# A change to a kernel

A Trainium2 kernel in Tile for eight cores. Each change is traced through the code before it is run; then its result is given, and at the end why.

## The inputs

From the reference program:

~~~python
kernel_name = 'mk_flamingo_gated_d1_seqx_r4_29505f'
~~~

The reference program's inputs, by name, type and shape, before any split over the cores:

~~~text
x: bfloat16 [8, 256, 512]
ctx_2048: bfloat16 [8, 256, 512]
g_xattn: bfloat16 [1]
g_ffn: bfloat16 [1]
L0_xattn_Wq: bfloat16 [256, 256]
L0_xattn_bq: bfloat16 [256]
L0_xattn_Wk: bfloat16 [256, 256]
L0_xattn_bk: bfloat16 [256]
L0_xattn_Wv: bfloat16 [256, 256]
L0_xattn_bv: bfloat16 [256]
L0_xattn_Wo: bfloat16 [256, 256]
L0_xattn_bo: bfloat16 [256]
L0_ffn_gate_w: bfloat16 [12, 512]
L0_ffn_w1: bfloat16 [12, 320, 512]
L0_ffn_w2: bfloat16 [12, 512, 320]
L0_ffn_w3: bfloat16 [12, 320, 512]
~~~

## The kernel

This version passes the check below. Lines that stand in the diff are not repeated here, as marked.

~~~python
# ... lines 1 to 5 stand in the diff
AF = mybir.ActivationFunctionType
ALU = mybir.AluOpType
PAIR = ("core_a", "core_b")
ALL = ("core_a", "core_b", "hbm")
CAP = 64
def input_shard_spec():
    return {
        "x": (ALL, None, None),
        "ctx_2048": (ALL, None, None),
        "L0_ffn_w1": (PAIR, None, "hbm"),
        "L0_ffn_w3": (PAIR, None, "hbm"),
        "L0_ffn_w2": (PAIR, "hbm", None),
    }
def kernel(tc, ins, outs):
    with tc.manual_schedule():
        body(tc, ins, outs)
def body(tc, ins, outs):
    nc = tc.nc
    pe, act, dve, pool, sp = nc.tensor, nc.scalar, nc.vector, nc.gpsimd, nc.sync
    from contextlib import ExitStack
    es = ExitStack()
    sb = es.enter_context(tc.sbuf_pool(name="sb", bufs=1))
    ps = es.enter_context(tc.psum_pool(name="ps", bufs=1))
    def T(shape, dt, name):
        return sb.tile(shape, dt, name=name)
    SA = ps.tile([128, 3, 512], f32, name="SA")
    SB = ps.tile([128, 3, 512], f32, name="SB")
    OB = ps.tile([128, 512], f32, name="OB")
    MB = ps.tile([128, 512], f32, name="MB")
    bank = [SA[:, 0, :], SA[:, 1, :], SA[:, 2, :], SB[:, 0, :], SB[:, 1, :], SB[:, 2, :], OB[:], MB[:]]
    hbank = [b.bitcast(bf16) for b in bank]
    ctx = T([128, 2, 512], bf16, "ctx")
    x = T([128, 2, 512], bf16, "x")
    Wk, Wq, Wv, Wo = [T([128, 2, 256], bf16, n) for n in ("Wk", "Wq", "Wv", "Wo")]
    rows = T([1, 3, 272], bf16, "rows")
    gts = T([128, 2], bf16, "gts")
    gate = T([12, 512], bf16, "gate")
    w1ab = T([128, 3, 2, 256], bf16, "w1ab")
    w3ab = T([128, 3, 2, 256], bf16, "w3ab")
    wc = T([128, 3, 256], bf16, "wc")
# ... lines 46 to 58 stand in the diff
        sp.dma_start(out=wc[0:64, j], in_=w1[j, 256:320, :])
# ... lines 60 to 93 stand in the diff
                pe.transpose(hbank[bk][:, cb * 256 + ob * 128:cb * 256 + ob * 128 + 128], src[:, ob, cb * 128:cb * 128 + 128], idn[:])
        return dst, hbank[bk][:, 0:512].rearrange("p (a b) -> p a b", a=2)
    Kt = [[T([128, 512], bf16, f"K{a}{p}") for p in range(2)] for a in range(2)]
    Qt = [[T([128, 512], bf16, f"Q{a}{p}") for p in range(2)] for a in range(2)]
    bqc = T([128, 4], f32, "bqc")
    xn1 = T([128, 2, 512], bf16, "xn1")
    def kproj(oc, p, bk, eng=None):
        o = 128 * oc + 16 * p
        for cb in range(2):
            pe.matmul(bank[bk], WkT[:, cb, o:o + 128], ctx[:, cb, :], start=(cb == 0), stop=(cb == 1))
        if eng is act:
            act.activation(Kt[oc][p][:], bank[bk], AF.Identity)
        else:
            dve.tensor_copy(Kt[oc][p][:], bank[bk])
    def qproj(oc, p, bk, eng=None):
        o = 128 * oc + 16 * p
        for cb in range(2):
            pe.matmul(bank[bk], WqT[:, cb, o:o + 128], xn1[:, cb, :], start=(cb == 0), stop=(cb == 1))
        c = oc * 2 + p
        if eng is act:
            act.activation(Qt[oc][p][:], bank[bk], AF.Identity, bias=bqc[:, c:c + 1])
        else:
# ... lines 116 to 139 stand in the diff
        for oc in range(2):
            for p in range(2):
                for sbp in range(2):
                    for i in range(4):
# ... lines 144 to 154 stand in the diff
                sblk = sbp * 2 + s
                pe.matmul(Sb[g % 2][:, u, s * 256:s * 256 + 256],
                          Kt[oc][p][32 * i:32 * i + 16, sblk * 128:sblk * 128 + 128],
# ... lines 158 to 193 stand in the diff
                    pe.matmul(bank[bk][:, s * 256:s * 256 + 256], ctx[:, cb, sblk * 128:sblk * 128 + 128], WvT[:, cb, :],
                              start=(cb == 0), stop=(cb == 1), skip_group_check=True)
            v = bank[bk].rearrange("p (s a q k) -> p s a q k", s=2, a=8, q=2)
            for q in range(2):
                dst = Vaug[:, hf * 2:hf * 2 + 2].rearrange("p s (a q) k -> p s a q k", q=2)[:, :, :, q, 16 * q:16 * q + 16]
                dve.tensor_copy(dst, v[:, :, :, q, :])
    mine = [T([128, 2048], bf16, f"mine{j}") for j in range(3)]
# ... lines 201 to 219 stand in the diff
    brow = T([1, 256], bf16, "brow")
# ... lines 221 to 232 stand in the diff
    def gate_prep():
# ... lines 234 to 373 stand in the diff
            for ob in range(2):
                pe.matmul(o, xn2[:, ob, hb * 128:hb * 128 + 128], P[j][:, ob].rearrange("p a b -> p (a b)"), start=(ob == 0), stop=(ob == 1), skip_group_check=True)
        for n, b in enumerate((b0, b1)):
            dst = XgT[j][:, 2 * n:2 * n + 2].rearrange("p a b c -> p (a b c)")
            if n == 0:
# ... lines 379 to 456 stand in the diff
~~~

## The check

Each version is built for the chip and then run in the instruction-level simulator with its race detector on. The run must end, and the outputs must be finite and agree with the reference within bounds. A version can fail by a data race, a semaphore race, a deadlock, NaN or inf, wrong values, a read of memory that it has not written, or a refusal by the build. The simulator fills memory that was never written with NaN and refuses most reads of bytes that still belong to an earlier tile. Tile gives a tile its slot at its first write; tiles of one tag take their slots in the order in which the code first writes them, while other ready work may be reordered; a deadlock over slots is found when the kernel is built. The race detector takes semaphore waits and drains, with what follows from them, as order. Queue order serves between TensorE's matmuls and transposes, except in the row-tile case below; on another engine it does not order a compute instruction's write after an earlier compute instruction's read, whatever the distance. It also counts as data races, when nothing orders them, two engines on one PSUM bank and 32-partition quadrant, reads included; two matmuls from different row tiles of one tiling mode into one bank and quadrant; and two Pool instructions in which different Q7 cores both read or both write the same 16 partitions, the cores being counted from each operand's start partition. A wait on an engine's compute instruction covers its earlier compute instructions. Most reads of SBUF or PSUM bytes last written under another tensor's name are refused, padding included.

## Change 1, to the kernel above

~~~diff
--- before.py
+++ after.py
@@ -1,5 +1,5 @@
 from concourse import mybir, bass
-from concourse.masks import make_identity
+from concourse.masks import make_identity, make_upper_triangular
 from concourse.libnrt import PhysicalAddress, logical_to_physical_core_id, get_dma_mask_from_physical
 bf16 = mybir.dt.bfloat16
 f32 = mybir.dt.float32
@@ -46,13 +46,13 @@
     w2r = T([128, 3, 2, 320], bf16, "w2r")
     def wsrc(n):
         return ins[n].rearrange("(a p) c -> p a c", p=128)
+    sp.dma_start(out=x[:], in_=ins["x"][0].rearrange("(a p) t -> p a t", p=128))
+    act.dma_start(out=Wk[:], in_=wsrc("L0_xattn_Wk"))
     sp.dma_start(out=ctx[:], in_=ins["ctx_2048"][0].rearrange("(a p) t -> p a t", p=128))
-    act.dma_start(out=x[:], in_=ins["x"][0].rearrange("(a p) t -> p a t", p=128))
-    sp.dma_start(out=Wk[:], in_=wsrc("L0_xattn_Wk"))
     act.dma_start(out=Wq[:], in_=wsrc("L0_xattn_Wq"))
+    sp.dma_start(out=rows[:, 0, 0:256], in_=ins["L0_xattn_bq"][:].unsqueeze(0))
     sp.dma_start(out=Wv[:], in_=wsrc("L0_xattn_Wv"))
     w1, w2, w3 = ins["L0_ffn_w1"], ins["L0_ffn_w2"], ins["L0_ffn_w3"]
-    sp.dma_start(out=rows[:, 0, 0:256], in_=ins["L0_xattn_bq"][:].unsqueeze(0))
     def wload(j):
         sp.dma_start(out=w1ab[:, j], in_=w1[j, 0:256, :].rearrange("(a p) h -> p a h", p=128))
         sp.dma_start(out=w3ab[:, j], in_=w3[j, 0:256, :].rearrange("(a p) h -> p a h", p=128))
@@ -60,34 +60,38 @@
         sp.dma_start(out=wc[64:128, j], in_=w3[j, 256:320, :])
         sp.dma_start(out=w2r[:, j], in_=w2[j].rearrange("(a p) f -> p a f", p=128))
     wload(0)
+    wload(1)
     sp.dma_start(out=gts[:, 0:1], in_=ins["g_xattn"][:].unsqueeze(0).broadcast_to([128, 1]))
     sp.dma_start(out=gts[:, 1:2], in_=ins["g_ffn"][:].unsqueeze(0).broadcast_to([128, 1]))
+    wload(2)
     sp.dma_start(out=rows[:, 1, 0:256], in_=ins["L0_xattn_bv"][:].unsqueeze(0))
     sp.dma_start(out=rows[:, 2, 0:256], in_=ins["L0_xattn_bo"][:].unsqueeze(0))
-    wload(1)
     sp.dma_start(out=Wo[:], in_=wsrc("L0_xattn_Wo"))
     for j in range(3):
         sp.dma_start(out=gate[4 * j:4 * j + 4, :], in_=ins["L0_ffn_gate_w"].rearrange("(k j) t -> j k t", j=3)[j])
-    wload(2)
+    ones = T([128, 512], bf16, "ones")
+    dve.memset(ones[:], 1.0)
     idn = T([128, 128], bf16, "idn")
     make_identity(nc, idn[:])
-    ones = T([128, 512], bf16, "ones")
-    dve.memset(ones[:], 1.0)
-    eps = T([128, 2], f32, "eps")
     mhalf = T([128, 2], f32, "mhalf")
-    dve.memset(mhalf[:], -0.5)
     WkT = T([128, 2, 272], bf16, "WkT")
     WqT = T([128, 2, 272], bf16, "WqT")
     WvT = T([128, 2, 256], bf16, "WvT")
-    dve.memset(rows[:, :, 256:272], 0.0)
+    oness = T([128, 2, 32], bf16, "oness")
+    Vaug = T([128, 4, 16, 32], bf16, "Vaug")
+    warm = T([128, 1], f32, "warm")
     dve.memset(WkT[:, :, 256:272], 0.0)
     dve.memset(WqT[:, :, 256:272], 0.0)
-    oness = T([128, 2, 32], bf16, "oness")
+    dve.memset(mhalf[:], -0.5)
+    dve.memset(rows[:, :, 256:272], 0.0)
     dve.memset(oness[:], 0.0)
     dve.memset(oness[:, 0, 0:16], 1.0)
     dve.memset(oness[:, 1, 16:32], 1.0)
-    Vaug = T([128, 4, 16, 32], bf16, "Vaug")
+    act.activation(warm[:], ones[:, 0:1], AF.Exp)
     pool.memset(Vaug[:], 0.0)
+    def spin(n, bk=6):
+        for _ in range(n):
+            pe.matmul(bank[bk], ones[:, 0:128], ones[:], start=True, stop=True, skip_group_check=True)
     def wtrans(src, bk, dst):
         for cb in range(2):
             for ob in range(2):
@@ -116,24 +120,30 @@
             dve.tensor_scalar(out=Qt[oc][p][:], in0=bank[bk], scalar1=bqc[:, c:c + 1], scalar2=None, op0=ALU.add)
     st1 = T([128, 2, 6], f32, "st1")
     mv1 = T([128, 2, 2], f32, "mv1")
+    eps = T([128, 2], f32, "eps")
     rs1 = T([128, 2], f32, "rs1")
-    d, s = wtrans(Wk, 0, WkT)
-    dve.tensor_copy(d[:, :, 0:256], s)
     for b in range(2):
         dve.bn_stats(st1[:, b, :], x[:, b, :])
+    for b in range(2):
         dve.bn_aggr(mv1[:, b, :], st1[:, b, :])
-    pool.tensor_scalar(out=eps[:], in0=mv1[:, :, 1], scalar1=1e-5, scalar2=None, op0=ALU.add)
+    dve.tensor_scalar(out=eps[:], in0=mv1[:, :, 1], scalar1=1e-5, scalar2=None, op0=ALU.add)
     pool.tensor_tensor(out=rs1[:], in0=eps[:], in1=mhalf[:], op=ALU.pow)
-    kproj(0, 0, 3, act)
-    d, s = wtrans(Wq, 1, WqT)
+    spin(9)
+    d, s = wtrans(Wk, 3, WkT)
     act.activation(d[:, :, 0:256], s, AF.Identity)
+    d, s = wtrans(Wq, 4, WqT)
+    act.activation(d[:, :, 0:256], s, AF.Identity)
+    kproj(0, 0, 5, act)
+    kproj(0, 1, 3, act)
+    wtrans(Wv, 7, WvT)
     for oc in range(2):
         for p in range(2):
             o = 128 * oc + 16 * p
-            pe.matmul(bank[7][:, oc * 2 + p:oc * 2 + p + 1], rows[0:1, 0, o:o + 128], ones[0:1, 0:1], start=True, stop=True, skip_group_check=True)
+            pe.matmul(bank[0][:, oc * 2 + p:oc * 2 + p + 1], rows[0:1, 0, o:o + 128], ones[0:1, 0:1], start=True, stop=True, skip_group_check=True)
+    dve.tensor_copy(bqc[:], bank[0][:, 0:4])
     for b in range(2):
         dve.tensor_scalar(out=xn1[:, b, :], in0=x[:, b, :], scalar1=mv1[:, b, 0:1], scalar2=rs1[:, b:b + 1], op0=ALU.subtract, op1=ALU.mult)
-    dve.tensor_copy(bqc[:], bank[7][:, 0:4])
+    spin(2)
     qproj(0, 0, 4, act)
     bus = []
     for th in range(2):
@@ -144,11 +154,12 @@
                         bus.append((th, oc, p, sbp, i))
     groups = [bus[a:a + 3] for a in range(0, len(bus), 3)]
     G = len(groups)
-    E = [T([128, 3, 512], bf16, f"E{i}") for i in range(3)]
+    NE = 4
+    E = [T([128, 3, 512], bf16, f"E{i}") for i in range(NE)]
     Sb = [SA, SB]
     attnT = T([128, 2, 512], bf16, "attnT")
-    osb = [T([128, 512], f32, f"osb{i}") for i in range(2)]
-    rec = [T([128, 256], f32, f"rec{i}") for i in range(2)]
+    osb = T([128, 512], f32, "osb")
+    rec = T([128, 256], f32, "rec")
     def scores(g):
         for s in range(2):
             for u, (th, oc, p, sbp, i) in enumerate(groups[g]):
@@ -158,36 +169,33 @@
                           Qt[oc][p][32 * i:32 * i + 16, th * 256:th * 256 + 256], start=True, stop=True, skip_group_check=True)
     def exps(g):
         n = len(groups[g])
-        act.activation(E[g % 3][:, 0:n, :], Sb[g % 2][:, 0:n, :], AF.Exp, scale=0.25)
-    def finish(th, oc, last):
-        k = oc
-        src = bank[6]
-        if not last:
-            dve.tensor_copy(osb[k][:], bank[6])
-            src = osb[k][:]
-        dve.reciprocal(rec[k][:], src[:, 256:512])
-        dve.tensor_tensor(out=attnT[:, oc, th * 256:th * 256 + 256], in0=src[:, 0:256], in1=rec[k][:], op=ALU.mult)
-    def pv(g):
-        segs = {}
-        for u, b in enumerate(groups[g]):
-            segs.setdefault((b[0], b[1]), []).append((u, b))
-        for (th, oc), lst in segs.items():
-            for s in range(2):
-                for kind in range(2):
-                    for u, (_, _, p, sbp, i) in lst:
-                        sblk = sbp * 2 + s
-                        first = p == 0 and sbp == 0 and s == 0 and kind == 0
-                        lhsT = Vaug[:, sblk, 8 * oc + 2 * i + p, :] if kind == 0 else oness[:, p, :]
-                        pe.matmul(bank[6][32 * i:32 * i + 32, kind * 256:kind * 256 + 256], lhsT,
-                                  E[g % 3][:, u, s * 256:s * 256 + 256], start=first, stop=True, skip_group_check=True)
-            last = lst[-1][1]
-            if last[2:] == (1, 1, 3):
-                finish(th, oc, th == 1 and oc == 1)
+        act.activation(E[g % NE][:, 0:n, :], Sb[g % 2][:, 0:n, :], AF.Exp, scale=0.25)
+    def finish(th, oc):
+        dve.tensor_copy(osb[:], bank[6])
+        dve.reciprocal(rec[:], osb[:, 256:512])
+        dve.tensor_tensor(out=attnT[:, oc, th * 256:th * 256 + 256], in0=osb[:, 0:256], in1=rec[:], op=ALU.mult)
+    def finish_piece(th, oc, q):
+        a = q * 128
+        dve.reciprocal(rec[:, a:a + 128], bank[6][:, 256 + a:384 + a])
+        dve.tensor_tensor(out=attnT[:, oc, th * 256 + a:th * 256 + a + 128], in0=bank[6][:, a:a + 128], in1=rec[:, a:a + 128], op=ALU.mult)
+    def pv(bt):
+        for s in range(2):
+            for kind in range(2):
+                for n in range(4 * bt, 4 * bt + 4):
+                    th, oc, p, sbp, i = bus[n]
+                    g, u = n // 3, n % 3
+                    sblk = sbp * 2 + s
+                    first = p == 0 and sbp == 0 and s == 0 and kind == 0
+                    lhsT = Vaug[:, sblk, 8 * oc + 2 * i + p, :] if kind == 0 else oness[:, p, :]
+                    pe.matmul(bank[6][32 * i:32 * i + 32, kind * 256:kind * 256 + 256], lhsT,
+                              E[g % NE][:, u, s * 256:s * 256 + 256], start=first, stop=True, skip_group_check=True)
+        if bt % 4 == 3 and bt < 15:
+            th, oc = bus[4 * bt][0:2]
+            finish(th, oc)
     def vproj():
-        d, s = wtrans(Wv, 7, WvT)
-        dve.tensor_copy(d[:], s)
+        dve.tensor_copy(WvT[:], hbank[7][:, 0:512].rearrange("p (a b) -> p a b", a=2))
         for hf in range(2):
-            bk = 2 if hf == 0 else 5
+            bk = 6 + hf
             for s in range(2):
                 for cb in range(2):
                     sblk = hf * 2 + s
@@ -201,19 +209,19 @@
     every = [T([128, 8, 2048], bf16, f"every{j}") for j in range(3)]
     for j in range(3):
         pool.memset(mine[j][64:128, 1792:2048], 0.0)
-    def wt13(j, hc):
+    def wt13(j, hc, bk):
         hs = slice(hc * 128, hc * 128 + 128)
         for n, src in enumerate((w1ab[:, j, 0, hs], w3ab[:, j, 0, hs], w1ab[:, j, 1, hs], w3ab[:, j, 1, hs], wc[:, j, hs])):
-            pe.transpose(hbank[7][:, n * 128:n * 128 + 128], src, idn[:])
-        dve.tensor_copy(mine[j][:, hc * 640:hc * 640 + 640], hbank[7][:, 0:640])
-    def wt2(j):
+            pe.transpose(hbank[bk][:, n * 128:n * 128 + 128], src, idn[:])
+        dve.tensor_copy(mine[j][:, hc * 640:hc * 640 + 640], hbank[bk][:, 0:640])
+    def wt2(j, bk):
         for c in range(2):
             for hb in range(2):
-                pe.transpose(hbank[7][:, c * 256 + hb * 128:c * 256 + hb * 128 + 128], w2r[:, j, hb, c * 128:c * 128 + 128], idn[:])
+                pe.transpose(hbank[bk][:, c * 256 + hb * 128:c * 256 + hb * 128 + 128], w2r[:, j, hb, c * 128:c * 128 + 128], idn[:])
         for hb in range(2):
-            pe.transpose(hbank[7][0:64, 512 + hb * 128:512 + hb * 128 + 128], w2r[:, j, hb, 256:320], idn[:])
-        dve.tensor_copy(mine[j][:, 1280:1792], hbank[7][:, 0:512])
-        dve.tensor_copy(mine[j][0:64, 1792:2048], hbank[7][0:64, 512:768])
+            pe.transpose(hbank[bk][0:64, 512 + hb * 128:512 + hb * 128 + 128], w2r[:, j, hb, 256:320], idn[:])
+        dve.tensor_copy(mine[j][:, 1280:1792], hbank[bk][:, 0:512])
+        dve.tensor_copy(mine[j][0:64, 1792:2048], hbank[bk][0:64, 512:768])
     tg = T([128, 2], f32, "tg")
     WoT = T([128, 2, 256], bf16, "WoT")
     bvc = T([128, 2], bf16, "bvc")
@@ -221,12 +229,14 @@
     gateT = T([128, 4, 12], bf16, "gateT")
     gsum = T([128, 12], f32, "gsum")
     def wo_prep():
+        act.activation(tg[:], gts[:], AF.Tanh)
         d, s = wtrans(Wo, 7, WoT)
         dve.tensor_scalar(out=d[:], in0=s, scalar1=tg[:, 0:1], scalar2=None, op0=ALU.mult)
     def bias_prep():
         for cb in range(2):
             pe.matmul(bank[7][:, 256 + cb:257 + cb], rows[0:1, 1, cb * 128:cb * 128 + 128], ones[0:1, 0:1], start=True, stop=True, skip_group_check=True)
         dve.tensor_copy(bvc[:], bank[7][:, 256:258])
+    def bias_prep2():
         for cb in range(2):
             pe.matmul(bank[7][0:1, 0:256], bvc[:, cb:cb + 1], WoT[:, cb, :], start=(cb == 0), stop=(cb == 1), skip_group_check=True)
         dve.scalar_tensor_tensor(out=brow[:], in0=rows[0:1, 2, 0:256], scalar=tg[0:1, 0:1], in1=bank[7][0:1, 0:256], op0=ALU.mult, op1=ALU.add)
@@ -234,140 +244,169 @@
         for tb in range(4):
             pe.transpose(hbank[7][:, tb * 12:tb * 12 + 12], gate[:, tb * 128:tb * 128 + 128], idn[0:12, 0:12])
         dve.tensor_copy(gateT[:].rearrange("p a b -> p (a b)"), hbank[7][:, 0:48])
+    def gate_prep2():
         for tb in range(4):
             pe.matmul(bank[7][:, 256:268], ones[:, 0:128], gateT[:, tb, :], start=(tb == 0), stop=(tb == 3), skip_group_check=True)
         dve.tensor_copy(gsum[:], bank[7][:, 256:268])
     x1 = T([128, 2, 512], f32, "x1")
     x1T = T([128, 4, 256], bf16, "x1T")
     st2 = T([128, 2, 2, 6], f32, "st2")
-    def x1_half(th, bk):
+    def x1_mm(th, bk, ob, cbs, rest):
         ts = slice(th * 256, th * 256 + 256)
+        o = bank[bk][:, ob * 256:ob * 256 + 256]
+        if rest:
+            pe.matmul(o, idn[:], x[:, ob, ts], start=(ob == 0), stop=False, skip_group_check=True)
+            pe.matmul(o, brow[0:1, ob * 128:ob * 128 + 128], ones[0:1, 0:256], start=False, stop=False, skip_group_check=True)
+        for cb in cbs:
+            pe.matmul(o, WoT[:, cb, ob * 128:ob * 128 + 128], attnT[:, cb, ts], start=False, stop=True, skip_group_check=True)
+    def x1_stats(th, bk, ob):
+        dve.bn_stats(st2[:, ob, th, :], bank[bk][:, ob * 256:ob * 256 + 256])
+    def x1t_mm(th, bk, tl, cbs, rest):
+        tb = th * 2 + tl
+        tsl = slice(tb * 128, tb * 128 + 128)
+        o = bank[bk][:, tl * 256:tl * 256 + 256]
+        if rest:
+            pe.matmul(o, ones[0:1, 0:128], brow[:], start=(tl == 0), stop=False, skip_group_check=True)
+            for ob in range(2):
+                pe.matmul(o[:, ob * 128:ob * 128 + 128], x[:, ob, tsl], idn[:], start=False, stop=False, skip_group_check=True)
+        for cb in cbs:
+            pe.matmul(o, attnT[:, cb, tsl], WoT[:, cb, :], start=False, stop=True, skip_group_check=True)
+    def x1a():
         for ob in range(2):
-            o = bank[bk][:, ob * 256:ob * 256 + 256]
-            for cb in range(2):
-                pe.matmul(o, WoT[:, cb, ob * 128:ob * 128 + 128], attnT[:, cb, ts], start=(cb == 0), stop=False, skip_group_check=True)
-            pe.matmul(o, idn[:], x[:, ob, ts], start=False, stop=False, skip_group_check=True)
-            pe.matmul(o, brow[0:1, ob * 128:ob * 128 + 128], ones[0:1, 0:256], start=False, stop=True, skip_group_check=True)
+            x1_mm(0, 7, ob, (), True)
+    def x1b():
         for ob in range(2):
-            dve.bn_stats(st2[:, ob, th, :], bank[bk][:, ob * 256:ob * 256 + 256])
-        dve.tensor_copy(x1[:, :, ts], bank[bk].rearrange("p (a b) -> p a b", a=2))
-    def x1t_half(th, bk, eng):
+            x1_mm(0, 7, ob, (0, 1), False)
+        for ob in range(2):
+            x1_stats(0, 7, ob)
+        dve.tensor_copy(x1[:, :, 0:256], bank[7].rearrange("p (a b) -> p a b", a=2))
+    def x1ta():
         for tl in range(2):
-            tb = th * 2 + tl
-            tsl = slice(tb * 128, tb * 128 + 128)
-            o = bank[bk][:, tl * 256:tl * 256 + 256]
-            for cb in range(2):
-                pe.matmul(o, attnT[:, cb, tsl], WoT[:, cb, :], start=(cb == 0), stop=False, skip_group_check=True)
-            pe.matmul(o, ones[0:1, 0:128], brow[:], start=False, stop=False, skip_group_check=True)
-            for ob in range(2):
-                pe.matmul(o[:, ob * 128:ob * 128 + 128], x[:, ob, tsl], idn[:], start=False, stop=True, skip_group_check=True)
-        dst = x1T[:, th * 2:th * 2 + 2, :].rearrange("p a b -> p (a b)")
-        if eng is act:
-            act.activation(dst, bank[bk], AF.Identity)
-        else:
-            dve.tensor_copy(dst, bank[bk])
+            x1t_mm(0, 7, tl, (), True)
+    def x1tb():
+        for tl in range(2):
+            x1t_mm(0, 7, tl, (0, 1), False)
+        dve.tensor_copy(x1T[:, 0:2, :].rearrange("p a b -> p (a b)"), bank[7])
     iota1 = T([128, 2, 4, CAP], bf16, "iota1")
     pool.iota(iota1[:], [[0, 2], [0, 4], [1, CAP]], base=1, channel_multiplier=0, allow_small_or_imprecise_dtypes=True)
     tri = T([128, 128], bf16, "tri")
-    from concourse.masks import make_upper_triangular
     make_upper_triangular(nc, tri[:], val=1.0, diag=True)
     gat = [T([128, 8, 512], bf16, f"gat{i}") for i in range(2)]
     H = [T([128, 2, 3, CAP], bf16, f"H{i}") for i in range(6)]
     for i in range(6):
         pool.memset(H[i][64:128, :, 2, :], 0.0)
-    act.activation(tg[:], gts[:], AF.Tanh)
     cc_cm = tc.collective(replica_groups=[list(range(8))], shared_outs=[e[:] for e in every], sems=3)
     cc = cc_cm.__enter__()
     incs = []
     def bcast(j):
         incs.append(cc.remote_dma_broadcast_einops(every[j][:], mine[j][:], remote_sem=cc.sems[j], repeat="R p f -> S p R f"))
-    def wunit(j, n):
+    def wu(j, n, bk=7):
         if n < 2:
-            wt13(j, n)
+            wt13(j, n, bk)
         else:
-            wt2(j)
+            wt2(j, bk)
             bcast(j)
-    bg = {}
-    seq = [lambda: kproj(1, 0, 7), lambda: qproj(1, 0, 7), lambda: wunit(0, 0), lambda: wunit(0, 1), lambda: wunit(0, 2),
-           lambda: kproj(1, 1, 7), lambda: qproj(1, 1, 7),
-           lambda: wunit(1, 0), lambda: wunit(1, 1), lambda: wunit(1, 2),
-           lambda: wunit(2, 0), lambda: wunit(2, 1), lambda: wunit(2, 2),
-           wo_prep, bias_prep, gate_prep, lambda: x1_half(0, 7), lambda: x1t_half(0, 7, dve)]
+    bg = {
+        0: [lambda: vproj(), lambda: qproj(0, 1, 5)],
+        1: [lambda: wu(0, 0), lambda: wu(0, 1, 6)],
+        2: [lambda: wu(0, 2)],
+        3: [lambda: kproj(1, 0, 7)], 4: [lambda: qproj(1, 0, 7)],
+        5: [lambda: kproj(1, 1, 7)], 6: [lambda: qproj(1, 1, 7)],
+        7: [lambda: wu(1, 0)], 8: [lambda: wu(1, 1)], 9: [lambda: wu(1, 2)],
+        10: [lambda: wu(2, 0)], 11: [lambda: wu(2, 1)], 12: [lambda: wu(2, 2)],
+        13: [wo_prep, bias_prep], 14: [gate_prep], 15: [bias_prep2, gate_prep2],
+        16: [x1a], 17: [x1b], 18: [x1ta], 19: [x1tb],
+    }
     scores(0)
-    vproj()
-    kproj(0, 1, 7)
-    qproj(0, 1, 7)
+    nb_done = 0
     for g in range(G):
         exps(g)
+        if g == 0:
+            for f in bg[0]:
+                f()
+            scores(1)
+            continue
         if g + 1 < G:
             scores(g + 1)
-        if g < len(seq):
-            seq[g]()
-        pv(g)
+        while nb_done < 16 and 4 * nb_done + 3 <= 3 * g - 1:
+            pv(nb_done)
+            nb_done += 1
+        for f in bg.get(g, []):
+            f()
+    scr = T([128, 1], f32, "scr")
+    act.activation(scr[:], tg[:, 0:1], AF.Silu)
+    for ob in range(2):
+        x1_mm(1, 4, ob, (0,), True)
+    for tl in range(2):
+        x1t_mm(1, 5, tl, (0,), True)
+    while nb_done < 16:
+        pv(nb_done)
+        nb_done += 1
     pool.memset(gat[0][:], 0.0)
     pool.memset(gat[1][:], 0.0)
-    scr = T([128, 1], f32, "scr")
-    act.activation(scr[:], tg[:, 0:1], AF.Silu)
-    x1_half(1, 0)
-    x1t_half(1, 1, act)
+    def logits(tb):
+        for ob in range(2):
+            pe.matmul(bank[2][:, ob * 16:ob * 16 + 12], x1T[:, tb, ob * 128:ob * 128 + 128], gateT[:, tb, :], start=(tb == 0 and ob == 0), stop=True, skip_group_check=True)
+    logits(0)
+    logits(1)
+    finish_piece(1, 1, 0)
+    finish_piece(1, 1, 1)
+    spin(3, 0)
+    x1t_mm(1, 5, 0, (1,), False)
+    act.activation(x1T[:, 2, :], bank[5][:, 0:256], AF.Identity)
+    spin(1, 0)
+    for ob in range(2):
+        x1_mm(1, 4, ob, (1,), False)
+    x1t_mm(1, 5, 1, (1,), False)
+    act.activation(x1T[:, 3, :], bank[5][:, 256:512], AF.Identity)
+    logits(2)
+    logits(3)
     mv2 = T([128, 2, 2], f32, "mv2")
     rs2 = T([128, 2], f32, "rs2")
     ve2 = T([128, 2], f32, "ve2")
     nm = T([128, 2], f32, "nm")
     nb = T([128, 2], f32, "nb")
-    for ob in range(2):
-        dve.bn_aggr(mv2[:, ob, :], st2[:, ob, :, :].rearrange("p a b -> p (a b)"))
-    pool.tensor_scalar(out=ve2[:], in0=mv2[:, :, 1], scalar1=1e-5, scalar2=None, op0=ALU.add)
-    pool.tensor_tensor(out=rs2[:], in0=ve2[:], in1=mhalf[:], op=ALU.pow)
-    dve.tensor_scalar(out=nm[:], in0=mv2[:, :, 0], scalar1=-1.0, scalar2=None, op0=ALU.mult)
-    for ob in range(2):
-        for tb in range(4):
-            pe.matmul(bank[2][:, ob * 16:ob * 16 + 12], x1T[:, tb, ob * 128:ob * 128 + 128], gateT[:, tb, :], start=(tb == 0), stop=(tb == 3), skip_group_check=True)
     lt = T([128, 2, 12], f32, "lt")
     top = T([128, 2, 8], f32, "top")
     M = T([128, 2, 12], bf16, "M")
     M1 = T([128, 2, 12], f32, "M1")
     for ob in range(2):
+        x1_stats(1, 4, ob)
+    for ob in range(2):
+        dve.bn_aggr(mv2[:, ob, :], st2[:, ob, :, :].rearrange("p a b -> p (a b)"))
+    dve.tensor_scalar(out=ve2[:], in0=mv2[:, :, 1], scalar1=1e-5, scalar2=None, op0=ALU.add)
+    pool.tensor_tensor(out=rs2[:], in0=ve2[:], in1=mhalf[:], op=ALU.pow)
+    dve.tensor_scalar(out=nm[:], in0=mv2[:, :, 0], scalar1=-1.0, scalar2=None, op0=ALU.mult)
+    for ob in range(2):
         dve.scalar_tensor_tensor(out=lt[:, ob, :], in0=gsum[:], scalar=nm[:, ob:ob + 1], in1=bank[2][:, ob * 16:ob * 16 + 12], op0=ALU.mult, op1=ALU.add)
+    for ob in range(2):
         dve.max(top[:, ob, :], lt[:, ob, :])
     dve.tensor_tensor(out=M[:], in0=lt[:], in1=top[:, :, 1:2].broadcast_to([128, 2, 12]), op=ALU.is_ge)
+    spin(4, 0)
     pe.matmul(bank[3][:, 0:12], tri[:], M[:, 0, :], start=True, stop=True, skip_group_check=True)
     pe.matmul(bank[3][:, 12:24], tri[:], M[:, 1, :], start=True, stop=False, skip_group_check=True)
     pe.matmul(bank[3][:, 12:24], ones[:, 0:128], M[:, 0, :], start=False, stop=True, skip_group_check=True)
+    spin(3, 0)
     PM = T([128, 2, 12], bf16, "PM")
     dve.tensor_tensor(out=PM[:], in0=bank[3][:, 0:24].rearrange("p (a b) -> p a b", a=2), in1=M[:], op=ALU.mult)
     dve.tensor_tensor(out=nb[:], in0=nm[:], in1=rs2[:], op=ALU.mult)
     xn2 = T([128, 2, 512], bf16, "xn2")
-    act.activation(xn2[:, 0, :], x1[:, 0, :], AF.Identity, bias=nb[:, 0:1], scale=rs2[:, 0:1])
-    act.activation(xn2[:, 1, :], x1[:, 1, :], AF.Identity, bias=nb[:, 1:2], scale=rs2[:, 1:2])
-    P = [T([128, 2, 4, CAP], bf16, f"P{j}") for j in range(3)]
+    x1p = bank[4].rearrange("p (a b) -> p a b", a=2)
+    pool.tensor_scalar(out=xn2[:, 1, 0:256], in0=x1[:, 1, 0:256], scalar1=mv2[:, 1, 0:1], scalar2=rs2[:, 1:2], op0=ALU.subtract, op1=ALU.mult)
+    act.activation(xn2[:, 0, 0:256], x1[:, 0, 0:256], AF.Identity, bias=nb[:, 0:1], scale=rs2[:, 0:1])
+    act.activation(xn2[:, 0, 256:512], x1p[:, 0, :], AF.Identity, bias=nb[:, 0:1], scale=rs2[:, 0:1])
+    act.activation(xn2[:, 1, 256:512], x1p[:, 1, :], AF.Identity, bias=nb[:, 1:2], scale=rs2[:, 1:2])
     def carve(t, n, shape_pat, **kw):
         flat = t[:] if len(t.shape) == 2 else t[:].rearrange({3: "p a b -> p (a b)", 4: "p a b c -> p (a b c)"}[len(t.shape)])
         return [flat[:, a * n:(a + 1) * n].rearrange(shape_pat, **kw) for a in range(flat.shape[1] // n)]
+    P = [t[:].rearrange("p (a b c) -> p a b c", a=2, b=4) for t in (Kt[0][0], Kt[0][1], Kt[1][0])]
     Pw = carve(w1ab, 512, "p (a b c) -> p a b c", a=2, b=4)
-    for j in range(3):
-        dve.tensor_tensor(out=P[j][:], in0=iota1[:], in1=PM[:, :, 4 * j:4 * j + 4].unsqueeze(3).broadcast_to([128, 2, 4, CAP]), op=ALU.is_equal)
-    dd = T([128, 2], f32, "dd")
-    tt = T([128, 2], f32, "tt")
-    lo = T([128, 2], f32, "lo")
-    hi = T([128, 2], f32, "hi")
-    cw = T([128, 2, 12], f32, "cw")
-    cwb = T([128, 2, 12], bf16, "cwb")
-    dve.tensor_tensor(out=dd[:], in0=top[:, :, 0], in1=top[:, :, 1], op=ALU.subtract)
-    dve.tensor_tensor(out=dd[:], in0=dd[:], in1=rs2[:], op=ALU.mult)
-    act.activation(tt[:], dd[:], AF.Tanh, scale=0.5)
-    dve.tensor_scalar(out=hi[:], in0=tt[:], scalar1=tg[:, 1:2], scalar2=None, op0=ALU.mult)
-    dve.tensor_scalar(out=lo[:], in0=tt[:], scalar1=-0.5, scalar2=0.5, op0=ALU.mult, op1=ALU.add)
-    dve.tensor_scalar(out=lo[:], in0=lo[:], scalar1=tg[:, 1:2], scalar2=None, op0=ALU.mult)
-    for ob in range(2):
-        dve.tensor_scalar(out=M1[:, ob, :], in0=lt[:, ob, :], scalar1=top[:, ob, 0:1], scalar2=hi[:, ob:ob + 1], op0=ALU.is_ge, op1=ALU.mult)
-        dve.scalar_tensor_tensor(out=cwb[:, ob, :], in0=M[:, ob, :], scalar=lo[:, ob:ob + 1], in1=M1[:, ob, :], op0=ALU.mult, op1=ALU.add)
     PwT = carve(w3ab, 256, "p (a b) -> p a b", a=2)
     XgT = (carve(Vaug, 1024, "p (a b c) -> p a b c", a=4, b=4) + carve(E[2], 1024, "p (a b c) -> p a b c", a=4, b=4))[:3]
     Yt = [E[i // 3][:, i % 3, :] for i in range(6)]
-    for j in range(3):
-        cc.wait_inc(cc.sems[j], incs[j], acquire=[every[j][:]])
-    cc_cm.__exit__(None, None, None)
+    fin = [t[:].rearrange("p (a b) -> p a b", a=2) for t in (Qt[0][0], Qt[0][1])]
+    def onehot(j):
+        dve.tensor_tensor(out=P[j], in0=iota1[:], in1=PM[:, :, 4 * j:4 * j + 4].unsqueeze(3).broadcast_to([128, 2, 4, CAP]), op=ALU.is_equal)
     def dispatch(j, b0, b1):
         for hb in range(4):
             o = bank[b0 if hb < 2 else b1][:, (hb % 2) * 256:(hb % 2) * 256 + 256]
@@ -379,78 +418,121 @@
                 dve.tensor_copy(dst, bank[b])
             else:
                 act.activation(dst, bank[b], AF.Identity)
+    dd = T([128, 2], f32, "dd")
+    tt = T([128, 2], f32, "tt")
+    lo = T([128, 2], f32, "lo")
+    hi = T([128, 2], f32, "hi")
+    cwb = T([128, 2, 12], bf16, "cwb")
+    def cweights():
+        dve.tensor_scalar(out=hi[:], in0=tt[:], scalar1=tg[:, 1:2], scalar2=None, op0=ALU.mult)
+        dve.tensor_scalar(out=lo[:], in0=tt[:], scalar1=-0.5, scalar2=0.5, op0=ALU.mult, op1=ALU.add)
+        dve.tensor_scalar(out=lo[:], in0=lo[:], scalar1=tg[:, 1:2], scalar2=None, op0=ALU.mult)
+        for ob in range(2):
+            dve.tensor_scalar(out=M1[:, ob, :], in0=lt[:, ob, :], scalar1=top[:, ob, 0:1], scalar2=hi[:, ob:ob + 1], op0=ALU.is_ge, op1=ALU.mult)
+            dve.scalar_tensor_tensor(out=cwb[:, ob, :], in0=M[:, ob, :], scalar=lo[:, ob:ob + 1], in1=M1[:, ob, :], op0=ALU.mult, op1=ALU.add)
     Sa = [T([128, 2, 3, CAP], bf16, f"Sa{i}") for i in range(2)]
     def stage1(pr, bx, by):
         j, q = pr // 2, pr % 2
         X = bank[bx][:, 0:384].rearrange("p (e c s) -> p e c s", e=2, c=3)
         Yb = bank[by][:, 0:256].rearrange("p (e c s) -> p e c s", e=2, c=2)
-        for e in range(2):
-            k = 2 * q + e
-            for n in range(5):
+        for n in (0, 2, 4, 1, 3):
+            for e in range(2):
+                k = 2 * q + e
                 o = (X[:, e, 0], Yb[:, e, 0], X[:, e, 1], Yb[:, e, 1], X[:, e, 2])[n]
                 for hb in range(4):
                     c0 = (hb % 2) * 640 + n * 128
                     pe.matmul(o, every[j][:, 2 * k + hb // 2, c0:c0 + 128], XgT[j][:, hb, k, :], start=(hb == 0), stop=(hb == 3), skip_group_check=True)
         S = Sa[pr % 2]
         act.activation(S[:], X, AF.Silu)
+        dve.tensor_tensor(out=H[pr][0:64, :, 2, :], in0=S[0:64, :, 2, :], in1=X[64:128, :, 2, :], op=ALU.mult)
         dve.tensor_tensor(out=H[pr][:, :, 0:2, :], in0=S[:, :, 0:2, :], in1=Yb, op=ALU.mult)
-        dve.tensor_tensor(out=H[pr][0:64, :, 2, :], in0=S[0:64, :, 2, :], in1=X[64:128, :, 2, :], op=ALU.mult)
-    def stage2(pr, bk):
-        j, q = pr // 2, pr % 2
-        for c in range(3):
-            for e in range(2):
-                k = 2 * q + e
-                pe.matmul(bank[bk][64 * e:64 * e + 64, :], H[pr][:, e, c, :], every[j][:, 2 * k:2 * k + 2, 1280 + c * 256:1536 + c * 256],
-                          start=(c == 0), stop=(c == 2), skip_group_check=True)
-        if pr % 2:
-            act.activation(Yt[pr], bank[bk], AF.Identity)
+    def stage2(j, hf, bk, eng):
+        for q in range(2):
+            pr = 2 * j + q
+            for c in range(3):
+                for e in range(2):
+                    k = 2 * q + e
+                    pe.matmul(bank[bk][64 * e:64 * e + 64, q * 256:q * 256 + 256], H[pr][:, e, c, :], every[j][:, 2 * k + hf, 1280 + c * 256:1536 + c * 256],
+                              start=(c == 0), stop=(c == 2), skip_group_check=True)
+        y = Yt[hf * 3 + j]
+        if eng is act:
+            act.activation(y, bank[bk], AF.Identity)
         else:
-            dve.tensor_copy(Yt[pr], bank[bk])
-    def pwt(j):
-        dve.tensor_tensor(out=Pw[j], in0=P[j][:], in1=cwb[:, :, 4 * j:4 * j + 4].unsqueeze(3).broadcast_to([128, 2, 4, CAP]), op=ALU.mult)
+            dve.tensor_copy(y, bank[bk])
+    def pw(j):
+        pool.tensor_tensor(out=Pw[j], in0=P[j], in1=cwb[:, :, 4 * j:4 * j + 4].unsqueeze(3).broadcast_to([128, 2, 4, CAP]), op=ALU.mult)
+    def pwt(j, bk):
         v = Pw[j].rearrange("p o (q e) s -> p o q (e s)", q=2)
         for q in range(2):
             for ob in range(2):
-                pe.transpose(hbank[2][:, (q * 2 + ob) * 128:(q * 2 + ob) * 128 + 128], v[:, ob, q, :], idn[:])
+                pe.transpose(hbank[bk][:, (q * 2 + ob) * 128:(q * 2 + ob) * 128 + 128], v[:, ob, q, :], idn[:])
         for q in range(2):
-            dve.tensor_copy(PwT[2 * j + q].rearrange("p a b -> p (a b)"), hbank[2][:, q * 256:q * 256 + 256])
-    def combine(pr):
-        for ob in range(2):
-            pe.matmul(bank[6 + ob], PwT[pr][:, ob, :], Yt[pr], start=(pr == 0), stop=(pr == 5), skip_group_check=True)
+            dve.tensor_copy(PwT[2 * j + q].rearrange("p a b -> p (a b)"), hbank[bk][:, q * 256:q * 256 + 256])
+    def combine(j, hf, bk):
+        for q in range(2):
+            pr = 2 * j + q
+            for ob in range(2):
+                pe.matmul(bank[bk][:, ob * 256:ob * 256 + 256], PwT[pr][:, ob, :], Yt[hf * 3 + j][:, q * 256:q * 256 + 256],
+                          start=(pr == 0 and ob == 0), stop=True, skip_group_check=True)
+    onehot(0)
+    dispatch(0, 0, 1)
+    onehot(1)
+    dve.tensor_tensor(out=dd[:], in0=top[:, :, 0], in1=top[:, :, 1], op=ALU.subtract)
+    dve.tensor_tensor(out=dd[:], in0=dd[:], in1=rs2[:], op=ALU.mult)
+    act.activation(tt[:], dd[:], AF.Tanh, scale=0.5)
+    onehot(2)
+    cweights()
     for j in range(3):
-        dispatch(j, 0, 1)
-    for pr in range(6):
-        if pr % 2 == 0:
-            pwt(pr // 2)
-        stage1(pr, 3 if pr % 2 == 0 else 0, 4 if pr % 2 == 0 else 1)
-        if pr >= 1:
-            stage2(pr - 1, 5)
-        if pr >= 2:
-            combine(pr - 2)
-    stage2(5, 5)
-    combine(4)
-    combine(5)
-    fin = [T([128, 512], bf16, f"fin{i}") for i in range(2)]
-    for ob in range(2):
-        dve.tensor_tensor(out=fin[ob][:], in0=bank[6 + ob], in1=x1[:, ob, :], op=ALU.add)
+        pw(j)
+    for j in range(3):
+        cc.wait_inc(cc.sems[j], incs[j], acquire=[every[j][:]])
+    cc_cm.__exit__(None, None, None)
+    dispatch(1, 2, 3)
+    dve.tensor_copy(x1[:, :, 256:512], x1p)
+    stage1(0, 5, 6)
+    dispatch(2, 0, 1)
+    stage1(1, 7, 4)
+    stage1(2, 5, 6)
+    pwt(0, 2)
+    stage1(3, 7, 4)
+    pwt(1, 3)
+    stage1(4, 5, 6)
+    pwt(2, 2)
+    stage1(5, 7, 4)
+    stage2(0, 0, 0, dve)
+    stage2(1, 0, 1, act)
+    stage2(2, 0, 2, dve)
+    combine(0, 0, 3)
+    combine(1, 0, 3)
+    stage2(0, 1, 0, act)
+    combine(2, 0, 3)
+    dve.tensor_tensor(out=fin[0], in0=bank[3].rearrange("p (a b) -> p a b", a=2), in1=x1[:, :, 0:256], op=ALU.add)
+    stage2(1, 1, 1, act)
+    stage2(2, 1, 2, dve)
+    combine(0, 1, 5)
+    combine(1, 1, 5)
+    combine(2, 1, 5)
+    dve.tensor_tensor(out=fin[1], in0=bank[5].rearrange("p (a b) -> p a b", a=2), in1=x1[:, :, 256:512], op=ALU.add)
     with tc.collective(replica_groups=[list(range(8))], shared_outs=[t[:] for t in gat], sems=2) as gc:
-        for arm in tc.SwitchCoreId([mybir.EngineType.Pool], n=256):
-            me = arm.logical % 8
-            p0 = logical_to_physical_core_id(arm.logical - me, arm.node_id_4, trn_type="TRN2")
-            pa = PhysicalAddress.from_phys(p0)
-            m = get_dma_mask_from_physical(int(arm) % 128, p0)
-            for i in range(2):
+        for i in range(2):
+            for arm in tc.SwitchCoreId([mybir.EngineType.Pool], n=256):
+                me = arm.logical % 8
+                p0 = logical_to_physical_core_id(arm.logical - me, arm.node_id_4, trn_type="TRN2")
+                pa = PhysicalAddress.from_phys(p0)
+                m = get_dma_mask_from_physical(int(arm) % 128, p0)
                 gc.remote_dma_fused([bass.RemoteDMATransfer(
-                    dma_engine_mask=m, srcs=[bass.Src(fin[i][:])],
+                    dma_engine_mask=m, srcs=[bass.Src(fin[i].rearrange("p a b -> p (a b)"))],
                     dsts=[bass.Dst(gat[i][:, me, :], rid=arm.pa.rid, pnc=pa.pnc, write_sem=gc.sems[i].sem)], alu_op=0)])
-        for arm in tc.SwitchCoreId([mybir.EngineType.Pool], n=256):
-            me = arm.logical % 8
-            base = arm.logical - me
-            p0 = logical_to_physical_core_id(base, arm.node_id_4, trn_type="TRN2")
-            tot = sum(bin(get_dma_mask_from_physical(logical_to_physical_core_id(base + r, arm.node_id_4, trn_type="TRN2"), p0)).count("1") for r in range(8))
-            if me == 0:
-                for i in range(2):
+        for i in range(2):
+            for arm in tc.SwitchCoreId([mybir.EngineType.Pool], n=256):
+                me = arm.logical % 8
+                base = arm.logical - me
+                p0 = logical_to_physical_core_id(base, arm.node_id_4, trn_type="TRN2")
+                tot = sum(bin(get_dma_mask_from_physical(logical_to_physical_core_id(base + r, arm.node_id_4, trn_type="TRN2"), p0)).count("1") for r in range(8))
+                if me == 0:
                     gc.wait_inc(gc.sems[i], tot, acquire=[gat[i][:]])
-    for i in range(2):
-        sp.dma_start(out=outs[0][:, 128 * i:128 * i + 128, :].rearrange("b p t -> p b t"), in_=gat[i][:])
+            for ob in range(2):
+                (sp if ob == 0 else act).dma_start(
+                    out=outs[0][:, 128 * ob:128 * ob + 128, 256 * i:256 * i + 256].rearrange("b p t -> p b t"),
+                    in_=gat[i][:].rearrange("p b (a t) -> p b a t", a=2)[:, :, ob, :])
     es.close()
~~~

### Trace

1. Hunks, in order.
 - Import of `make_upper_triangular` moves to the top.
 - Load DMAs of `x`, `Wk`, `ctx`, `rows` and `wload(1)`, `wload(2)` are reordered over sp and act.
 - Setup: memsets move, `warm` is new, `eps` becomes a later DVE write, and `spin` writes bank 6 (OB) or bank 0.
 - Prologue: `wtrans` uses banks 3, 4, 7; `kproj` 5 and 3; the `bqc` columns go to bank 0.
 - Attention: `E` has 4 buffers; `osb` and `rec` are single; `pv` goes by batches of 4; `finish_piece` is new.
 - `vproj` uses banks 6 and 7; `wt13` and `wt2` take a bank.
 - `wo_prep`, `bias_prep`, `gate_prep` and x1 are split into parts on bank 7.
 - The schedule list `seq` becomes the dict `bg`; the loop body is reordered; the tail uses banks 2, 4, 5, 0.
 - FFN: `P` lies in Kt, `fin` in Qt, `Yt` in E[0] and E[1], `XgT` in Vaug and E[2]; `stage2` and `combine` work by t-half.
 - Sends, waits and output DMAs go by t-half, the DMAs inside the collective.

2. Prologue. `ones` is written by `dve.memset(ones[:], 1.0)` before `warm` and `spin` read it. `eps` is written by `dve.tensor_scalar` ahead of the Pool `pow`, which also reads `mhalf`, memset earlier. WkT and WqT columns 256:272 are memset, so `o + 128` at its largest, 144 + 128 = 272, reads written bytes. Bank 7 keeps the Wv transposes until `vproj` copies them, because `bqc` now uses bank 0 and `spin(2)` uses bank 6. Nothing is lost there.

3. Does `vproj` on bank 6 disturb `pv`? `pv(0)` needs 3 <= 3g - 1, so it is first issued at g = 2. `wu(0, 1, 6)` runs at g = 1 and its DVE copy precedes it. For `pv(0)`, `first` clears bank 6 in quadrant i, and the kind = 1 matmul then overwrites clear columns. The accumulation holds.

4. Does E with four buffers lose data? `exps(g)` overwrites group g - 4, items up to 3g - 10. The preceding trip issued every batch with 4nb + 3 <= 3g - 4, so items through at least 3g - 7 have been consumed. At g = 21, batches 0 to 14 are issued; batch 15 (items 60 to 63) follows, reading E[0] and E[1]. The reuse distance is enough.

5. Are projections issued before the scores that read them? The order of `bus` comes from `for th`, `for oc`, `for p`, `for sbp`, `for i`. Thus oc = 0, p = 0 is n = 0 to 7, p = 1 is 8 to 15, and oc = 1, p = 0 starts at n = 16. Group 5 is n = 15, 16, 17. Group 2 is n = 6, 7, 8.
 - Group 2 needs Kt[0][1] and Qt[0][1]: `kproj(0, 1, 3, act)` is in the prologue and `qproj(0, 1, 5)` in `bg[0]`. `scores(2)` is issued at g = 1, later. Fine.
 - Group 5 needs Kt[1][0] and Qt[1][0]. Its call is `scores(g + 1)` at g = 4.

6. Trip by trip. From g = 1 on, the body is `exps(g)`, then `scores(g + 1)`, then the `pv` loop, and only last `for f in bg.get(g, []): f()`. At g = 3: `scores(4)` (n = 12 to 14), then `bg[3]` = `kproj(1, 0, 7)`, which writes Kt[1][0]. At g = 4: `exps(4)`, `scores(5)`, pv, then `bg[4]` = `qproj(1, 0, 7)`. So `scores(5)` with u = 1 and u = 2 reads `Qt[oc][p][32 * i:32 * i + 16, ...]` with oc = 1, p = 0 before the only instruction that writes `Qt[1][0]` is traced.

7. Can another line close this? A search of the printed calls gives `qproj(0, 0, 4, act)`, `qproj(0, 1, 5)`, `qproj(1, 0, 7)` and `qproj(1, 1, 7)`; only the third writes Qt[1][0]. The left-out lines 144 to 154 fall inside the hunk that appends to `bus` and defines `scores`, which is printed. The old list had `qproj(1, 0, 7)` at `seq[1]`, issued at g = 1, long before `scores(5)`. The new dict delays it by three trips. Under `tc.manual_schedule()`, dependencies follow written order: the read comes first, so the later write becomes a write after a read and no wait can turn it round. The tile has no write, hence no slot or contents of its own, at that read.

8. Are the other late projections affected? oc = 1, p = 1 starts at n = 24, group 8, with scores issued at g = 7. `kproj(1, 1, 7)` and `qproj(1, 1, 7)` run at g = 5 and 6. That pair is in time; only the Qt[1][0] slot is one trip late.

9. x1 on bank 7: `x1a` starts ob = 0 with a clearing matmul, ob = 1 overwrites clear bits, and `x1b` adds at g = 17, when 12 batches are done, so `attnT` for th = 0 is written. For th = 1, banks 4 and 5 last held group 19; `scores(21)` fills bank 3 only. `brow` is ready from g = 15. Sound.

10. FFN: XgT takes two 1024-column pieces of Vaug and one of E[2]; Yt takes E[0] and E[1], so they are disjoint. `combine` starts bank 3 only at pr = 0, ob = 0, with no foreign matmul into that bank before the half ends. P in Kt and `fin` in Qt keep the same tensor names. The ACT and DVE reads of bank 4 are serialised by Tile.

11. Output: `fin[i]` columns are (ob, t), `gat[i]` is viewed as `p b a t`, and the destination is `128 * ob`, `256 * i`: consistent. Each i has its own semaphore, and its DMA follows the acquire.

12. The forecast is that the version fails at `scores(5)`, a read of `Qt[1][0]` before its first write, certain on every schedule since the program order itself is inverted. If the read were let through, its NaN fill would spread through `exps(5)`, but the unwritten read comes first.

Verdict before the run: it reads memory that it has not written, or goes out of bounds (chance of passing: 4 in 100).

### Result

The version read memory that it had not written, or went out of bounds.

~~~text
concourse.bass_interp.WorkerFailure: Worker process crashed during simulation: 1 (exit code 1), 2 (exit code 1), 3 (exit code 1), 4 (exit code 1), 5 (exit code 1), 6 (exit code 1), 7 (exit code 1), 8 (exit code 1)
Worker 1 raised RuntimeError: Attempt to read data for sbuf tensor Q10_177 (id: 34) accessed memory that's uninitialized
(The other workers' errors are in this exception's `raised`, and on stderr.)
~~~

## Trying a fix

Step 6 found this fault: tensor `Q10_177` in the message is `Qt[1][0]`, read by `scores(5)` before `qproj(1, 0, 7)` in `bg[4]`. The repair must place that projection in trip 3 at the latest; beside its `kproj` in `bg[3]`, the other slots stay.

~~~diff
--- before.py
+++ after.py
@@ -311,5 +311,5 @@
         1: [lambda: wu(0, 0), lambda: wu(0, 1, 6)],
         2: [lambda: wu(0, 2)],
-        3: [lambda: kproj(1, 0, 7)], 4: [lambda: qproj(1, 0, 7)],
+        3: [lambda: kproj(1, 0, 7), lambda: qproj(1, 0, 7)],
         5: [lambda: kproj(1, 1, 7)], 6: [lambda: qproj(1, 1, 7)],
         7: [lambda: wu(1, 0)], 8: [lambda: wu(1, 1)], 9: [lambda: wu(1, 2)],
~~~

Both projections are now written at g = 3, and `scores(5)` follows at g = 4. The second reuses bank 7 only after the DVE copy of the first, an order Tile supplies, and `bg.get(g, [])` accepts the missing key 4. No buffer or semaphore is added. The remaining risk is a later fault in the rewritten tail, collectives or output path, which the early stop hid; the printed lines show none. Chance of passing: 83 in 100.

The patched version passed the check.

The run confirms that writing `Qt[1][0]` in trip 3 lets the version pass; the patched version was not run on a chip. The patch cures the fault. Trip 3 now carries two projections on bank 7 and trip 4 no background work, so the spread of one piece a trip is given up there. "must place that projection in trip 3 at the latest" is too strict: in trip 4, a call ahead of `scores(g + 1)` would also serve.

## Why change 1 failed

The rule comes from the message: a matmul's read of SBUF bytes that were never written is refused. Within a trip from g = 1 on, `scores(g + 1)` is written ahead of that trip's background work, so a projection listed under the same trip comes too late for that group. Before the change, `seq[1]` held the call and protected the read.

A chip would be harmed too (not run). By the code's own order the matmul would take whatever bytes lay in that SBUF region as Q, and the scores of those units would be wrong.

The trace in hindsight. The forecast was right. Step 6 decided it, by running g = 3 and g = 4 by hand; step 7 confirmed that no other printed call writes the tile.

Step 1 has a slip: `wo_prep` is not split but only gains the `Tanh` activation, and the x1 parts for th = 1 use banks 4 and 5, not 7. The first result settles only `Qt[1][0]`; the pass of the patched version supports the steps that found the rest sound, without testing any of them alone.

To carry over. When background work is moved into a table keyed by loop trip, check for each piece that writes a tile that its trip, and its place within that trip, comes in the written order before the first instruction that reads the tile; here that is a group of scores.
